# A change to a kernel

A Trainium2 kernel in raw Bass. Each change is traced through the code before it is run; then its result is given, and at the end why.

## The inputs

The reference program's inputs, by name, type and shape:

~~~text
L0_attn_a_x: float32 [1, 2048, 128]
L0_attn_a_w_attn: float32 [384, 128]
L0_attn_a_b_attn: float32 [384]
L0_attn_a_w_proj: float32 [128, 128]
L0_attn_a_b_proj: float32 [128]
L0_attn_b_q_w: float32 [128, 128]
L0_attn_b_q_b: float32 [128]
L0_attn_b_k_w: float32 [128, 128]
L0_attn_b_k_b: float32 [128]
L0_attn_b_v_w: float32 [128, 128]
L0_attn_b_v_b: float32 [128]
L0_attn_b_o_w: float32 [128, 128]
L0_attn_b_o_b: float32 [128]
L0_attn_b_qn_scale: float32 [128]
L0_attn_b_kn_scale: float32 [128]
L0_ffn_router_w: float32 [16, 128]
L0_ffn_correction_bias: float32 [16]
L0_ffn_gate_w: float32 [16, 128, 32]
L0_ffn_up_w: float32 [16, 128, 32]
L0_ffn_down_w: float32 [16, 32, 128]
L0_ffn_shared_gate_w: float32 [256, 128]
L0_ffn_shared_up_w: float32 [256, 128]
L0_ffn_shared_down_w: float32 [128, 256]
L1_attn_a_qkv: float32 [128, 3, 16, 64]
L1_attn_a_out_w: float32 [16, 64, 128]
L1_attn_a_rpe_bias: float32 [16, 256]
L1_attn_b_Wq: float32 [128, 128]
L1_attn_b_bq: float32 [128]
L1_attn_b_Wk: float32 [128, 128]
L1_attn_b_bk: float32 [128]
L1_attn_b_Wv: float32 [128, 128]
L1_attn_b_bv: float32 [128]
L1_attn_b_Wo: float32 [128, 128]
L1_attn_b_bo: float32 [128]
L1_ffn_Wg: float32 [128, 8]
L1_ffn_W1: float32 [8, 128, 512]
L1_ffn_b1: float32 [8, 512]
L1_ffn_W2: float32 [8, 512, 128]
L1_ffn_b2: float32 [8, 128]
~~~

## The kernel

This version passes the check below. Parts that the changes do not touch are left out, as marked.

~~~python
from contextlib import ExitStack
import numpy as np
import concourse.bass as bass
from concourse import mybir
F32 = mybir.dt.float32
BF16 = mybir.dt.bfloat16
I32 = mybir.dt.int32
U16 = mybir.dt.uint16
ALU = mybir.AluOpType
ACT = mybir.ActivationFunctionType
AX = mybir.AxisListType
T = 2048
NT = 16
# ... lines 14 to 19 left out
    def wait_ge(self, sem, value):
        if value > self.seen.get(sem.name, 0):
            self.e.wait_ge(sem, value)
            self.seen[sem.name] = value
class Ring:
    def __init__(self, size):
        self.size, self.head, self.live, self.at, self.over = size, 0, [], {}, {}
    def place(self, u, n):
        at = self.head if self.head + n <= self.size else 0
# ... lines 29 to 31 left out
        self.at[u], self.head = at, at + n
class TileOrder:
    def __init__(self, units, tiles, extras, space, bias):
        self.units, self.steps, self.no, self.kinds = units, [], {}, {}
        self.slot, self.before = {}, {}
        self.scored, self.turned = Ring(space[0]), Ring(space[1])
# ... lines 38 to 50 left out
        at = {"score": 0, "turn": 0, "close": 0, "shift": 0}
# ... lines 52 to 105 left out
        while True:
# ... lines 107 to 113 left out
            if kind == "score":
# ... lines 115 to 117 left out
                W = min(1024, 128 * (units[u][0] + 1) - 1024 * i)
# ... lines 119 to 194 left out
class GroupOrder:
    def __init__(self, units, pieces, extras, rings, space, prefer):
        self.units, self.steps, self.no, self.kinds = units, [], {}, {}
        self.slot, self.before = {}, {}
        self.evict, taken = {}, {"scalar": 0, "vector": 0}
        self.ring, self.ring_before, ring_of = {}, {}, []
        self.at = Ring(space)
# ... lines 202 to 210 left out
        last, at = None, {"score": 0, "turn": 0, "pv": 0, "mix": 0}
# ... lines 212 to 258 left out
        while at["mix"] < n:
# ... lines 260 to 271 left out
            if kind in ("score", "extra"):
# ... lines 273 to 276 left out
                if kind == "score":
                    u, i = step[1], step[3]
                    lo, hi = pieces(units[u][1])[i]
# ... lines 280 to 334 left out
def build(nc, a, out, stages):
    ctx = ExitStack()
    with ctx:
        A = ctx.enter_context(nc.sbuf_tensor("arena", [128, 53200], F32))
        PS = ctx.enter_context(nc.psum_tensor("ps", [128, 4096], F32))
        scr = {n: nc.dram_tensor(f"scr_{n}", [3, 128, T], BF16, kind="Internal").ap() for n in "qk"}
        by_head = {n: nc.dram_tensor(f"by_head_{n}", [16, k, 8, T], BF16, kind="Internal").ap() for n, k in (("q", 3), ("k", 5))}
# ... lines 342 to 344 left out
        def sem(name):
            return ctx.enter_context(nc.semaphore(name))
        def reg(at, n):
            return A[:, at:at + n]
        X = reg(0, 2048)
        HT = reg(2048, 2048)
        CST = reg(4096, 656)
        IDN, ONE, LST, BLK, PRE = (CST[:, 128 * i:128 * i + 128] for i in range(5))
        DEL = CST[:, 640:656]
        SM = reg(4880, 752)
        D0 = 5632
        def bank(b, n=512, o=0):
            return PS[:, 512 * b + o:512 * b + o + n]
        def tile(r, t):
            return r[:, 128 * t:128 * t + 128]
        def cols(r, c, n=512):
            return r[:, n * c:n * c + n]
# ... lines 362 to 364 left out
        x_ready = sem("x_ready")
        d_rpe, d_far, d_skew, d_skew_row, rpe_built = sem("d_rpe"), sem("d_far"), sem("d_skew"), sem("d_skew_row"), sem("rpe_built")
        ln_stats, ln_var, ln_eps, ln_sqrt = sem("ln_stats"), sem("ln_var"), sem("ln_eps"), sem("ln_sqrt")
        ln_rstd, ln_rows, ln_turned, ln_ht = sem("ln_rstd"), sem("ln_rows"), sem("ln_turned"), sem("ln_ht")
        qkv_made, qkv_biased = sem("qkv_made"), sem("qkv_biased")
        d_weights = sem("d_weights")
        stacked = [sem(f"stacked{i}") for i in range(7)]
# ... lines 372 to 402 stand in the diff
            e.dma_start(fend, CR[0:16, 129:130]).then_inc(d_far, 16)
# ... lines 404 to 407 left out
        def rpe_vector(e, w):
# ... lines 409 to 413 left out
            e.tensor_scalar(CU[0:16, 383:512], CU[0:16, 127:256], 0.0, CU[0:16, 382:383], ALU.mult, ALU.add).then_inc(rpe_built, 1)
            w.wait_ge(rpe_built, 3)
            e.tensor_copy(CR[0:16, :], CU[0:16, ::-1]).then_inc(rpe_built, 1)
        def start_sync(e, w):
            e.dma_start(by_tile(X), a["L0_attn_a_x"].rearrange("b (t p) c -> p (b t) c", p=128)).then_inc(d_x, 16)
# ... lines 419 to 427 left out
        def stage1():
            NF = [reg(D0 + 64 * t * (t + 1), 128 * (t + 1)) for t in range(NT)]
            AT = D0 + 17408
            space = (10112, 4992)
            ST = AT + sum(space)
            KS = reg(ST, 8192).bitcast(BF16)
            QS = [reg(ST + 8192 + 1024 * i, 1024).bitcast(BF16) for i in range(3)]
# ... lines 435 to 445 left out
            turned, evicted = sem("a_turned"), sem("a_evicted")
# ... lines 447 to 450 left out
            def qkv_sync(e, w):
# ... lines 452 to 465 left out
                for c in range(4):
                    for n, (_, j) in enumerate(terms):
                        at = 64 * (c % 2) + 8 * n
                        dst = KS[at:at + 8, :].rearrange("p (h c x) -> p h c x", h=16, c=2)[:, :, c // 2, :]
                        e.dma_start(dst, scr["k"][j].rearrange("(h d) x -> d h x", h=16)[:, :, 512 * c:512 * c + 512]).then_inc(d_k, 16)
            def split(e, w, n):
                i, j = n // 5, n % 5
                src = (k_t, q_t)[i] if j < 2 else rest
# ... lines 474 to 573 left out
            def sums_vector(e, w):
                w.wait_ge(evicted, 8)
                e.memset(cacc, 0.0).then_inc(f_carry, 1)
                for t in range(NT):
                    W = 128 * (t + 1)
# ... lines 579 to 603 left out
            def search_vector(e, w):
# ... lines 605 to 611 left out
                def settle(k, i):
                    lo, hi = edges(i)
# ... lines 614 to 650 left out
            def search_tensor(e, w):
# ... lines 652 to 654 left out
                for n, (k, i, t) in enumerate(counts):
                    W = 128 * (t + 1)
# ... lines 657 to 682 left out
            tiles = [t for x in pairs for t in x]
# ... lines 684 to 696 left out
            divided, flipped, added, placed = sem("a_divided"), sem("a_flipped"), sem("a_added"), sem("a_placed")
# ... lines 698 to 722 left out
            def scored_block(u, g):
                W = 128 * (units[u][0] + 1)
# ... lines 725 to 751 left out
            def attend_sync(e, w):
                for r, t in enumerate(tiles):
# ... lines 754 to 756 left out
                    for n, (i, _) in enumerate(terms):
                        for half in range(2):
                            at = 64 * half + 8 * n
                            dst = QS[r % 3][at:at + 8, :].rearrange("p (h x) -> p h x", h=16)
# ... lines 761 to 859 left out
            def attend_scalar(e, w):
                w.wait_ge(d_skew, 16)
                for step in plan.steps:
# ... lines 863 to 868 left out
                    if kind == "turn":
# ... lines 870 to 874 left out
                        W = 128 * blocks(units[u][0], kc)
                        src = PS[:, 512 * b:512 * b + 1024].rearrange("p (h x) -> p h x", h=2)[:, :, 0:W]
# ... lines 877 to 896 left out
            def attend_vector(e, w):
# ... lines 898 to 906 left out
                for step in plan.steps:
                    kind, u = step[:2]
                    if kind == "score":
                        g, i = step[2:]
                        t, k = units[u][0], plan.no[step]
                        lo, hi = 1024 * i, min(1024 * (i + 1), 128 * (t + 1))
# ... lines 913 to 986 left out
            def gpsimd(e, w):
                qkv_gpsimd(e, w)
# ... lines 989 to 996 stand in the diff
            RW = reg(o, 16); o += 16
            CB = reg(o, 16); o += 16
            HR = reg(o, 2048); o += 2048
            H = reg(o, 12288); o += 12288
# ... lines 1001 to 1003 left out
            EXP = [reg(o + 2048 * i, 2048) for i in range(4)]; o += 8192
            hv = H.rearrange("p (m n) -> p m n", m=6)
            v3 = lambda x: x.rearrange("p (t e) -> p t e", t=NT)
            sm = SM[:, 160:176]
# ... lines 1008 to 1010 left out
            ln = stage - 1
            def sync(e, w):
                w.wait_ge(x_ready, stage - 1)
                e.dma_start(W12, a["moe_w1"]).then_inc(moe["d_w"], 16)
                e.dma_start(WD.rearrange("p (k c) -> p k c", k=6), a["moe_w2"].rearrange("k p c -> p k c")).then_inc(moe["d_w"], 16)
                e.dma_start(RW, a["router_wT"]).then_inc(moe["d_w"], 16)
# ... lines 1017 to 1053 stand in the diff
                    w.wait_ge(moe["made"], 48 * r + 2 * k + 1)
# ... lines 1055 to 1060 stand in the diff
                    ins.then_inc(moe["routed"], 1)
                    done[0] += 1
# ... lines 1063 to 1070 left out
                w.wait_ge(moe["scored"], r + 1)
                step(e.tensor_tensor(v3(sb), v3(sco), CB.unsqueeze(1).to_broadcast([128, NT, 16]), ALU.add))
                yield
                for dst, x, y, op in ((h64(hi1), s4[:, :, 0], s4[:, :, 1], ALU.max), (h64(lo1), s4[:, :, 0], s4[:, :, 1], ALU.min),
# ... lines 1075 to 1078 left out
                    w.wait_ge(moe["routed"], done[0])
                    step(e.tensor_tensor(dst, x, y, op))
# ... lines 1081 to 1121 left out
                step(e.tensor_reduce(sm, v3(t1), AX.X, ALU.add))
                yield
                w.wait_ge(moe["routed"], done[0])
                step(e.tensor_scalar(sm, sm, 1e-20, None, ALU.add))
                yield
                w.wait_ge(moe["routed"], done[0])
                step(e.reciprocal(sm, sm))
                yield
                w.wait_ge(moe["routed"], done[0])
                step(e.tensor_tensor(v3(cmb), v3(t1), sm.unsqueeze(2).to_broadcast([128, NT, 16]), ALU.mult))
                assert done[0] == N_ROUTE * (r + 1), done
            def vector(e, w):
                w.wait_ge(x_ready, stage - 1)
                layernorm_vector(e, w, ln, HR)
                w.wait_ge(moe["d_w"], 64 * (r + 1))
                router = route(e, w)
                for k, (m_, c) in enumerate(pairs):
                    w.wait_ge(moe["made"], 48 * r + 2 * k + 2)
                    w.wait_ge(moe["gated"], 24 * r + k + 1)
                    e.tensor_tensor(hv[:, m_, 512 * c:512 * c + 512], bank((2 * k + 1) % 4), SG[k % 4], ALU.mult).then_inc(moe["hidden"], 1)
                    for _ in range(7):
# ... lines 1143 to 1159 stand in the diff
                    e.tensor_scalar(EXP[m_].rearrange("p (t e h) -> p t e h", t=NT, e=4),
                                    v3(cmb)[:, :, 4 * m_:4 * m_ + 4].unsqueeze(3).to_broadcast([128, NT, 4, 32]),
                                    1.0, 1.0, ALU.mult, ALU.mult).then_inc(moe["spread"], 1)
            return {"sync": sync, "tensor": tensor, "vector": vector, "scalar": scalar, "gpsimd": gpsimd}
        def stage3():
            hi = D0 + 30240
            VP = reg(hi, 8192); hi += 8192
            COT, SIT = reg(hi, 2048), reg(hi + 2048, 2048); hi += 4096
            W = reg(hi, 640); hi += 640
# ... lines 1169 to 1175 stand in the diff
            SK = [[reg(S[gr] + 2048 + 1024 * hp, 1024).bitcast(BF16) for hp in range(2)] for gr in range(4)]
            RS = 10
            o = D0 + 16384
            PTR = [reg(o + 1024 * i, 1024) for i in range(RS)]; o += 1024 * RS
            TMP = [reg(o, 512), reg(o + 512, 512)]; o += 1024
            ON = reg(o, 2048); o += 2048
            assert o <= D0 + 30240
            QT, KT = reg(S[3], 2048), reg(S[3] + 2048, 2048)
            splits = [("k", KT, 0, S[2], 2048), ("q", QT[:, 0:1024], 0, S[0], 1024), ("q", QT[:, 1024:2048], 1024, S[0] + 1536, 1024)]
# ... lines 1185 to 1193 stand in the diff
            scores, weighed, pv_made, ended, back, halves, placed = (sem("b_scores"), sem("b_weighed"), sem("b_pv_made"), sem("b_ended"), sem("b_back"),
                                                                    sem("b_halves"), sem("b_placed"))
# ... lines 1196 to 1200 left out
            extra = {4: [("more", 4)], 7: [("more", 5)], 41: [("more", 6)], 45: [("more", 7)],
# ... lines 1202 to 1219 left out
                    slabs.append(s)
            slab = {x: n for n, x in enumerate(slabs)}
# ... lines 1222 to 1228 stand in the diff
                e.dma_start(VB, a["L0_attn_b_v_b"].unsqueeze(0).to_broadcast([128, 128])).then_inc(d_w, 16)
                e.dma_start(XB, a["L0_attn_b_o_b"].unsqueeze(0).to_broadcast([128, 128])).then_inc(d_w, 16)
# ... lines 1231 to 1239 left out
                def load_q(gr, qh, landed):
                    x = slice(1024 * qh, 1024 * qh + 1024)
                    for g in range(4):
                        h, r = 4 * g + gr, 64 * (g % 2)
                        src = by_head["q"][h].rearrange("j d x -> (j d) x")
                        e.dma_start(SQ[gr][g // 2][r:r + 48, x], src[:, x].unsqueeze(0).to_broadcast([2, 24, 1024])).then_inc(landed, 16)
                        e.dma_start(SQ[gr][g // 2][r + 48:r + 64, x], src[0:16, x]).then_inc(landed, 16)
                def load_k(gr, landed):
                    for g in range(4):
                        h, r = 4 * g + gr, 64 * (g % 2)
                        src = bass.AP(by_head["k"].tensor, h * 40 * T + 8 * T, [[8 * T, 2], [T, 24], [1, T]])
                        e.dma_start(SK[gr][g // 2][r:r + 48, :], src).then_inc(landed, 16)
                        e.dma_start(SK[gr][g // 2][r + 48:r + 64, :], by_head["k"][h, 0:2].rearrange("j d x -> (j d) x")).then_inc(landed, 16)
                w.wait_ge(x_ready, 2)
# ... lines 1254 to 1266 left out
                    load_q(gr, 1, stacked[0 if gr == 0 else 3 + gr])
            def parts(s, j):
# ... lines 1269 to 1278 stand in the diff
                    w.wait_ge(weighed, 2 * x[1] + x[2] + 1)
                else:
                    by, k = {"more": (read, 2 * x[1] + 2), "back": (placed, x[1] + 1), "on": (on_copied, x[1] + 1), "proj": (on_added, x[1] + 1)}[x[0]]
# ... lines 1282 to 1292 stand in the diff
                    w.wait_ge(ln_ht, 8 + c + 1)
# ... lines 1294 to 1308 stand in the diff
                        free(w, slab[s])
                        project(s[1])
                    if s[0] == "v":
                        c = s[1]
                        w.wait_ge(ln_ht, 8 + c + 1)
                        if c < 2:
                            w.wait_ge(read, 8)
                        else:
                            w.wait_ge(v_biased, 4 * c - 4)
                        for t in range(4 * c, 4 * c + 4):
                            m = e.matmul(bank(6 + c % 2, 128, 128 * (t % 4)), tile(HT, t), W[:, 512:640], start=True, stop=True)
                        m.then_inc(v_made, 1)
                    if s[0] == "score":
                        u, kt, c = halfs[s[1]]
                        gr, qh = units[u]
                        for hp in range(2):
                            n = slab["score", s[1], hp]
# ... lines 1326 to 1353 left out
                    if s[0] == "back":
# ... lines 1355 to 1357 left out
                        for t in range(8):
                            m = e.transpose(PS[:, at(n) + 128 * t:at(n) + 128 * t + 128], OS[:, 128 * t:128 * t + 128], IDN)
                        m.then_inc(back, 1)
                    if s[0] == "on":
                        n = slab[s]
                        w.wait_ge(placed, 4 + 4 * (s[1] // 2))
                        free(w, n)
                        for t in range(4):
                            m = e.transpose(PS[:, at(n) + 128 * t:at(n) + 128 * t + 128], tile(ON, 4 * s[1] + t), IDN)
                        m.then_inc(on_turned, 1)
                    if s[0] == "proj":
                        n = slab[s]
                        w.wait_ge(on_copied, s[1] + 1)
                        free(w, n)
                        for t in range(4):
                            m = e.matmul(PS[:, at(n) + 128 * t:at(n) + 128 * t + 128], tile(HT, 4 * s[1] + t), WG, start=True, stop=True)
                        m.then_inc(on_made, 1)
            def scalar(e, w):
# ... lines 1376 to 1388 stand in the diff
                    w.wait_ge(scores, k + 1)
                    if k >= RS:
                        w.wait_ge(pv_made, (k - RS) // 2 + 1)
# ... lines 1392 to 1417 stand in the diff
                    if n >= 2:
                        w.wait_ge(roped, n - 1)
                    e.scalar_tensor_tensor(cols((QT, KT)[i], c), PS[:, place_of(n):place_of(n) + 512], COLS[:, 2 + 2 * i:3 + 2 * i], cols(COT, c), ALU.add, ALU.mult).then_inc(read, 1)
                    e.scalar_tensor_tensor(TMP[n % 2], PS[:, place_of(n) + 512:place_of(n) + 1024], COLS[:, 3 + 2 * i:4 + 2 * i], cols(SIT, c), ALU.add, ALU.mult).then_inc(read, 1)
                def add_pairs(n):
                    i, c = chunks[n]
                    dst = cols((QT, KT)[i], c)
                    w.wait_ge(read, 2 * n + 2)
                    e.tensor_tensor(dst, dst, TMP[n % 2], ALU.add).then_inc(roped, 1)
                def split(s):
                    _, src, _, _, width = splits[s]
                    rest = HN[:, 0:width]
                    if s == 0:
                        w.wait_ge(roped, 6)
                        w.wait_ge(ln_turned, 12)
# ... lines 1433 to 1435 left out
                    e.tensor_copy(parts(s, 0), src).then_inc(part, 1)
                    w.wait_ge(part, 4 * s + 1)
                    e.tensor_tensor(rest, src, parts(s, 0), ALU.subtract).then_inc(part, 1)
# ... lines 1439 to 1442 left out
                def divide(u):
                    gr, qh = units[u]
                    n = slab["back", u]
                    rows = PS[:, at(n):at(n) + 1024].rearrange("p (t g w) -> p t g w", t=8, g=4)
                    w.wait_ge(back, u + 1)
                    e.tensor_scalar(RS8, rows[:, :, :, 8], 1e-8, None, ALU.add).then_inc(halves, 1)
                    w.wait_ge(halves, 2 * u + 1)
                    e.reciprocal(RS8, RS8).then_inc(halves, 1)
                    w.wait_ge(halves, 2 * u + 2)
                    e.tensor_tensor(on5[:, 8 * qh:8 * qh + 8, :, gr, :], rows[:, :, :, 0:8], RS8.unsqueeze(3).to_broadcast([128, 8, 4, 8]), ALU.mult).then_inc(placed, 1)
                def take_on(c):
                    n = slab["on", c]
                    w.wait_ge(on_turned, c + 1)
                    e.tensor_copy(cols(HT, c), PS[:, at(n):at(n) + 512]).then_inc(on_copied, 1)
                def add_on(c):
                    n = slab["proj", c]
                    w.wait_ge(on_made, c + 1)
                    return e.tensor_tensor(cols(X, c), cols(X, c), PS[:, at(n):at(n) + 512], ALU.add)
# ... lines 1461 to 1464 left out
                        f(n + 1)
# ... lines 1466 to 1472 stand in the diff
                    add_pairs(n)
                split(0)
                split(1)
                e.tensor_tensor(by_tile(X), by_tile(X), XB.unsqueeze(1).to_broadcast([128, NT, 128]), ALU.add)
                for u in range(8):
# ... lines 1478 to 1488 left out
                    for c in range(2):
# ... lines 1490 to 1492 left out
                        e.tensor_copy(cols(OS, c), bank(6 + c)).then_inc(ended, 1)
# ... lines 1494 to 1497 left out
                add_on(3).then_inc(x_ready, 1)
            def gpsimd(e, w):
                e.memset(VP, 1.0).then_inc(zeroed, 1)
            return {"sync": sync, "tensor": tensor, "vector": vector, "scalar": scalar, "gpsimd": gpsimd}
        def stage5():
# ... lines 1503 to 1509 left out
            AT = o; o += 12288
# ... lines 1511 to 1517 stand in the diff
            v_evicted = {"scalar": sem("c_v_evicted_s"), "vector": sem("c_v_evicted_v")}
# ... lines 1519 to 1521 left out
            scores, biased, exped, turned = sem("c_scores"), sem("c_biased"), sem("c_exped"), sem("c_turned")
# ... lines 1523 to 1527 left out
            def pieces(t):
                W = 128 * (t + 1)
# ... lines 1530 to 1551 left out
            def sync(e, w):
# ... lines 1553 to 1559 left out
                for i in range(2):
                    rows = slice(64 * i, 64 * i + 64)
# ... lines 1562 to 1568 left out
            def free(w, step):
# ... lines 1570 to 1576 left out
                elif x[0] == "turn":
# ... lines 1578 to 1580 left out
                else:
                    k = plan.no[x]
                    if k % 4 < 2:
                        w.wait_ge(q_ready, 2 + 2 * (k // 4) + k % 4 + 1)
                    else:
# ... lines 1586 to 1596 stand in the diff
                def project(gr, k, o):
                    i, c = parts[k]
                    for q in range(2):
                        m = e.matmul(PS[:, o + 512 * q:o + 512 * q + 512], WV[:, 1024 * i + 128 * gr:1024 * i + 128 * gr + 128],
                                     HT[:, 1024 * c + 512 * q:1024 * c + 512 * q + 512], start=True, stop=True)
                    m.then_inc(projected, 1)
                w.wait_ge(v_evicted["scalar"], 16)
                w.wait_ge(v_evicted["vector"], 16)
                for k in range(4):
                    if k >= 2:
                        w.wait_ge(q_ready, k - 1)
                    project(0, k, 1024 * (k % 2))
                for step in plan.steps:
                    kind, u = step[:2]
                    gr, t = units[u] if u < len(units) else (None, None)
                    if kind == "score":
                        lo, hi = pieces(t)[step[3]]
# ... lines 1614 to 1623 left out
                    if kind == "turn":
# ... lines 1625 to 1629 left out
                        for g in range(2):
                            block = slot(u, t, g)
                            for b in range(nb):
                                for half in range(2):
                                    rows = slice(64 * half, 64 * half + 64)
# ... lines 1635 to 1657 left out
            def evict(e, w, u, kc, by):
                for half in range(2):
                    if plan.evict[u, kc, half][0] != by:
                        continue
                    w.wait_ge(turned, plan.count(("turn", u, kc)))
# ... lines 1663 to 1665 left out
                    W = 128 * min(4, units[u][1] + 1 - 4 * kc)
                    o = base(("turn", u, kc)) + 512 * half
                    dst, src = halves(plan.ring[u, kc])[:, half, 0:W], PS[:, o:o + W]
                    if by == "scalar":
                        e.copy(dst, src).then_inc(evicted_by["scalar"], 1)
                    else:
                        e.tensor_copy(dst, src).then_inc(evicted_by["vector"], 1)
            def take_q(e, w, gr, c, o):
# ... lines 1674 to 1676 left out
                e.tensor_scalar(QK5[gr % 2][0][:, 1024 * c:1024 * c + 1024], PS[:, o:o + 1024], 0.125, None, ALU.mult).then_inc(q_ready, 1)
            def take_k(e, w, gr, c, o):
                w.wait_ge(projected, 4 * gr + 2 + c + 1)
                if gr >= 2:
                    w.wait_ge(scores, 2 * last_score(16 * (gr - 1) - 1))
# ... lines 1682 to 1688 stand in the diff
                for c in range(2):
                    take_k(e, w, 0, c, 1024 * c)
                for step in plan.steps:
# ... lines 1692 to 1695 left out
                    if kind == "exp":
# ... lines 1697 to 1703 left out
                        e.activation(block, block, ACT.Exp, bias=mxs[:, col:col + 1], scale=-1.0, accum_out=sums(u)[:, g:g + 1]).then_inc(exped, 1)
                    if kind == "turn":
                        evict(e, w, *step[1:], "scalar")
                    if kind == "keep":
                        w.wait_ge(pv_made, plan.last_pv(u))
                        if u >= 2:
                            w.wait_ge(mixed, u - 1)
# ... lines 1711 to 1717 stand in the diff
                    e.tensor_copy(V[:, 512 * n:512 * n + 512], bank(n % 4)).then_inc(v_evicted["vector"], 1)
                for c in range(2):
                    take_q(e, w, 0, c, 1024 * c)
                w.wait_ge(v_made, 2 * NT)
                for i in range(2):
                    e.memset(WO[64 - 64 * i:128 - 64 * i, i, :], 0.0).then_inc(zeroed, 1)
                for step in plan.steps:
                    kind, u = step[:2]
                    gr, t = units[u] if u < len(units) else (None, None)
                    if kind == "score":
                        i = step[3]
                        ps = pieces(t)
                        lo, hi = ps[i]
                        for g in range(2):
# ... lines 1732 to 1736 left out
                            if over is not None:
                                w.wait_ge(turned, plan.last_turn(over))
# ... lines 1739 to 1779 left out
        def stage_ec(r, stage):
# ... lines 1781 to 1789 left out
            HR = reg(o, 2048); o += 2048
# ... lines 1791 to 1813 left out
            ln = stage - 1
# ... lines 1815 to 1837 left out
            def tensor(e, w):
# ... lines 1839 to 1847 left out
                def hidden(n):
# ... lines 1849 to 1961 left out
            def vector(e, w):
# ... lines 1963 to 2063 left out
                def scale(x):
                    w.wait_ge(ec["down"], f0 + x + 1)
                    w.wait_ge(ec["ready"], 4 * (f0 + x) + 4)
                    w.wait_ge(ec["scaled"], 2 * (f0 + x))
                    e.tensor_tensor(by_list(TY), by_list(bank(3 + x % 2)), tile(B2, x + 2).unsqueeze(1).to_broadcast([128, 4, 128]), ALU.add).then_inc(ec["scaled"], 1)
                    w.wait_ge(ec["scaled"], 2 * (f0 + x) + 1)
                    if f0 + x >= 2:
                        w.wait_ge(ec["d_added"], 64 * (f0 + x - 1))
                    e.tensor_tensor(by_list(Y[x % 2]), by_list(TY), GT[:, 4 * x:4 * x + 4].unsqueeze(2).to_broadcast([128, 4, 128]), ALU.mult).then_inc(ec["scaled"], 1)
# ... lines 2073 to 2134 left out
        def stage7():
# ... lines 2136 to 2140 left out
            HR = reg(o, 2048); o += 2048
# ... lines 2142 to 2144 left out
            d_w, made, biased = d_weights, sem("f7_made"), sem("f7_biased")
# ... lines 2146 to 2182 left out
            def vector(e, w):
# ... lines 2184 to 2201 left out
                e.tensor_tensor_reduce(M, K, V, 1.0, 0.0, ALU.mult, ALU.add, kv).then_inc(normed, 1)
                e.tensor_reduce(ks, K, AX.X, ALU.add).then_inc(normed, 1)
                w.wait_ge(normed, 2)
                e.tensor_scalar(V, Q, ks, 1e-6, ALU.mult, ALU.add).then_inc(normed, 1)
                w.wait_ge(normed, 3)
                e.reciprocal(V, V).then_inc(normed, 1)
                w.wait_ge(normed, 4)
                e.scalar_tensor_tensor(Q, Q, kv, V, ALU.mult, ALU.mult).then_inc(normed, 1)
                for c in range(4):
                    w.wait_ge(mixed, c + 1)
                    e.tensor_tensor(by_four(cols(G, c)), by_four(bank(c)), BO.unsqueeze(1).to_broadcast([128, 4, 128]), ALU.add).then_inc(outed, 1)
                    w.wait_ge(gelu, c + 1)
                    x = e.tensor_tensor(cols(X, c), cols(X, c), cols(G, c), ALU.add)
                x.then_inc(x_ready, 1)
# ... lines 2216 to 2222 stand in the diff
            w.wait_ge(x_ready, len(stages))
            e.dma_start(out.rearrange("b (t p) c -> p (b t) c", p=128), by_tile(X)).then_inc(d_out, 16)
# ... lines 2225 to 2258 left out
def constants():
# ... lines 2260 to 2264 left out
    inv = (1.0 / np.float32(10000.0) ** (np.arange(0, 8, 2, dtype=np.float32) / np.float32(8))).astype(np.float32)
# ... lines 2266 to 2303 left out
~~~

## The check

Each version is built for the chip and then run in the instruction-level simulator with its race detector on. The run must end, and the outputs must be finite and agree with the reference within bounds. A version can fail by a data race, a semaphore race, a deadlock, NaN or inf, wrong values, a read of memory that it has not written, or a refusal by the build. The simulator fills memory that was never written with NaN and refuses most reads of bytes that still belong to an earlier tile.

## Change 1, to the kernel above

~~~diff
--- before.py
+++ after.py
@@ -372,31 +372,70 @@
         ln_st = SM[:, 0:96].rearrange("p (t s) -> p t s", t=NT)
         ln_mv = SM[:, 96:128].rearrange("p (t s) -> p t s", t=NT)
         ln_sd, ln_rs = SM[:, 128:144], SM[:, 144:160]
-        def layernorm_vector(e, w, r, rows):
-            for t in range(NT):
+        LN_HEAD = SM[:, 192:224].rearrange("p (a t) -> p a t", a=2)
+        LN_ROOT = SM[:, 272:304].rearrange("p (a t) -> p a t", a=2)
+        LN_REC = SM[:, 304:336].rearrange("p (a t) -> p a t", a=2)
+        LN_INV = SM[:, 256:272]
+        rms, rms_rec = sem("b_rms"), sem("b_rms_rec")
+        ROWS3, ROWS5 = reg(50216, 2048), reg(42512, 2048)
+        def norm_moments(e, w, r, c):
+            tiles, four = range(4 * c, 4 * c + 4), slice(4 * c, 4 * c + 4)
+            for t in tiles:
                 e.bn_stats(ln_st[:, t, :], tile(X, t)).then_inc(ln_stats, 1)
-            for t in range(NT):
+            for t in tiles:
                 w.wait_ge(ln_stats, 16 * r + t + 1)
                 e.bn_aggr(ln_mv[:, t, :], ln_st[:, t, :]).then_inc(ln_var, 1)
-            w.wait_ge(ln_var, 16 * r + 16)
-            e.tensor_scalar(ln_sd, ln_mv[:, :, 1], 1e-5, None, ALU.add).then_inc(ln_eps, 1)
-            w.wait_ge(ln_sqrt, r + 1)
-            e.reciprocal(ln_rs, ln_sd).then_inc(ln_rstd, 1)
-            w.wait_ge(ln_rstd, r + 1)
-            for t in range(NT):
+            w.wait_ge(ln_var, 16 * r + 4 * c + 4)
+            if r != 2:
+                e.tensor_scalar(ln_sd[:, four], ln_mv[:, four, 1], 1e-5, None, ALU.add).then_inc(ln_eps, 1)
+                return
+            e.tensor_scalar(LN_HEAD[:, 0, four], ln_mv[:, four, 1], 1e-5, None, ALU.add).then_inc(rms, 1)
+            w.wait_ge(rms, 3 * c + 1)
+            e.reciprocal(LN_INV[:, four], LN_HEAD[:, 0, four]).then_inc(rms, 1)
+            w.wait_ge(rms, 3 * c + 2)
+            e.tensor_tensor(LN_HEAD[:, 1, four], LN_INV[:, four], ln_mv[:, four, 1], ALU.mult).then_inc(rms, 1)
+            w.wait_ge(rms, 3 * c + 3)
+            e.tensor_scalar(LN_HEAD[:, 1, four], LN_HEAD[:, 1, four], 1e-8, None, ALU.add).then_inc(ln_eps, 1)
+        def norm_rows(e, w, r, c, rows):
+            four = slice(4 * c, 4 * c + 4)
+            w.wait_ge(ln_sqrt, 4 * r + c + 1)
+            if r != 2:
+                e.reciprocal(ln_rs[:, four], ln_sd[:, four]).then_inc(ln_rstd, 1)
+            else:
+                e.reciprocal(LN_REC[:, :, four], LN_ROOT[:, :, four]).then_inc(rms_rec, 1)
+                w.wait_ge(rms_rec, c + 1)
+                e.tensor_tensor(ln_rs[:, four], LN_REC[:, 0, four], LN_REC[:, 1, four], ALU.mult).then_inc(ln_rstd, 1)
+            w.wait_ge(ln_rstd, 4 * r + c + 1)
+            for t in range(4 * c, 4 * c + 4):
                 e.tensor_scalar(tile(rows, t), tile(X, t), ln_mv[:, t, 0:1], ln_rs[:, t:t + 1], ALU.subtract, ALU.mult).then_inc(ln_rows, 1)
-        def layernorm_scalar(e, w, r):
-            w.wait_ge(ln_eps, r + 1)
-            e.activation(ln_sd, ln_sd, ACT.Sqrt).then_inc(ln_sqrt, 1)
+        def norm_root(e, w, r, c):
+            four = slice(4 * c, 4 * c + 4)
+            w.wait_ge(ln_eps, 4 * r + c + 1)
+            src, dst = (LN_HEAD[:, :, four], LN_ROOT[:, :, four]) if r == 2 else (ln_sd[:, four], ln_sd[:, four])
+            e.activation(dst, src, ACT.Sqrt).then_inc(ln_sqrt, 1)
+        def norm_turn(e, w, r, c, rows, b):
+            for t in range(4 * c, 4 * c + 4):
+                w.wait_ge(ln_rows, 16 * r + t + 1)
+                m = e.transpose(bank(b, 128, 128 * (t % 4)), tile(rows, t), IDN)
+            m.then_inc(ln_turned, 1)
+        def norm_take(e, w, r, c, b):
+            w.wait_ge(ln_turned, 4 * r + c + 1)
+            e.copy(cols(HT, c), bank(b)).then_inc(ln_ht, 1)
+        def layernorm_vector(e, w, r, rows):
+            norm_moments(e, w, r, 0)
             for c in range(4):
-                w.wait_ge(ln_turned, 4 * r + c + 1)
-                e.copy(cols(HT, c), bank(c)).then_inc(ln_ht, 1)
+                if c < 3:
+                    norm_moments(e, w, r, c + 1)
+                norm_rows(e, w, r, c, rows)
+        def layernorm_scalar(e, w, r, b=0):
+            norm_root(e, w, r, 0)
+            for c in range(4):
+                if c < 3:
+                    norm_root(e, w, r, c + 1)
+                norm_take(e, w, r, c, b + c)
         def layernorm_tensor(e, w, r, rows):
-            for t in range(NT):
-                w.wait_ge(ln_rows, 16 * r + t + 1)
-                m = e.transpose(bank(t // 4, 128, 128 * (t % 4)), tile(rows, t), IDN)
-                if t % 4 == 3:
-                    m.then_inc(ln_turned, 1)
+            for c in range(4):
+                norm_turn(e, w, r, c, rows, c)
         def rpe_sync(e, w):
             e.dma_start(RP[0:16, :], a["L1_attn_a_rpe_bias"]).then_inc(d_rpe, 16)
             w.wait_ge(rpe_built, 4)
@@ -989,8 +1028,8 @@
                 sums_gpsimd(e, w)
                 attend_gpsimd(e, w)
             return {"sync": sync, "tensor": tensor, "vector": vector, "scalar": scalar, "gpsimd": gpsimd}
-        moe = {n: sem(f"m_{n}") for n in ("d_w", "logits", "scored", "routed", "made", "gated", "hidden", "spread", "turned", "scaled", "summed")}
-        def stage_moe(r, stage):
+        moe = {n: sem(f"m_{n}") for n in ("d_w", "logits", "scored", "routed", "made", "gated", "hidden", "spread", "turned", "scaled", "summed", "added")}
+        def stage_moe(r, stage, next_rows):
             o = D0
             W12 = reg(o, 1536); o += 1536
             WD = reg(o, 768); o += 768
@@ -1017,37 +1056,56 @@
                 e.dma_start(CB, a["L0_ffn_correction_bias"].unsqueeze(0).to_broadcast([128, 16])).then_inc(moe["d_w"], 16)
             def tensor(e, w):
                 w.wait_ge(x_ready, stage - 1)
-                layernorm_tensor(e, w, ln, HR)
+                norm_turn(e, w, ln, 0, HR, 4)
                 w.wait_ge(moe["d_w"], 64 * (r + 1))
-                for t in range(NT):
-                    w.wait_ge(ln_ht, 4 * ln + t // 4 + 1)
-                    m = e.matmul(bank(4, 16, 16 * t), tile(HT, t), RW, start=True, stop=True)
-                m.then_inc(moe["logits"], 1)
+                shared = [(t, m_) for t in range(NT) for m_ in (4, 5)]
                 for k, (m_, c) in enumerate(pairs):
+                    w.wait_ge(ln_ht, 4 * ln + c + 1)
                     for half in range(2):
                         b = (2 * k + half) % 4
                         if k >= 2:
                             w.wait_ge(moe["gated" if half == 0 else "hidden"], 24 * r + k - 1)
                         e.matmul(bank(b), tile(W12, m_ + 6 * half), cols(HT, c), start=True, stop=True).then_inc(moe["made"], 1)
-                n = 0
-                for c in range(4):
+                    if k < 3:
+                        norm_turn(e, w, ln, k + 1, HR, 5 + k)
+                    if k == 3:
+                        for t in range(NT):
+                            m = e.matmul(bank(4, 16, 16 * t), tile(HT, t), RW, start=True, stop=True)
+                        m.then_inc(moe["logits"], 1)
+                    if k >= 8:
+                        t = k - 8
+                        w.wait_ge(moe["scored"], r + 1)
+                        w.wait_ge(moe["hidden"], 24 * r + 4 + t // 4 + 1)
+                        for m_ in (4, 5):
+                            e.matmul(bank(4 + t // 4, 128, 128 * (t % 4)), hv[:, m_, 128 * t:128 * t + 128], tile(WD, m_), start=(m_ == 4), stop=False)
+                def turn(c):
                     for m_ in range(4):
+                        n = 4 * c + m_
                         w.wait_ge(moe["spread"], 4 * r + m_ + 1)
-                        if n >= 3:
-                            w.wait_ge(moe["scaled"], 16 * r + n - 2)
+                        w.wait_ge(moe["hidden"], 24 * r + 24)
+                        if c:
+                            w.wait_ge(moe["scaled"], 16 * r + n - 3)
                         for t in range(4 * c, 4 * c + 4):
-                            m = e.transpose(bank(5 + n % 3, 128, 128 * (t % 4)), tile(EXP[m_], t), IDN)
+                            m = e.transpose(bank(m_, 128, 128 * (t % 4)), tile(EXP[m_], t), IDN)
                         m.then_inc(moe["turned"], 1)
-                        n += 1
-                    w.wait_ge(moe["hidden"], 24 * r + 24)
+                def routed(c):
                     w.wait_ge(moe["scaled"], 16 * r + 4 * c + 4)
                     for t in range(4 * c, 4 * c + 4):
-                        for m_ in range(6):
-                            m = e.matmul(bank(c, 128, 128 * (t % 4)), hv[:, m_, 128 * t:128 * t + 128], tile(WD, m_), start=(m_ == 0), stop=(m_ == 5))
+                        for m_ in range(4):
+                            m = e.matmul(bank(4 + c, 128, 128 * (t % 4)), hv[:, m_, 128 * t:128 * t + 128], tile(WD, m_), start=False, stop=(m_ == 3))
                     m.then_inc(moe["summed"], 1)
+                turn(0)
+                for c in range(4):
+                    if c < 3:
+                        turn(c + 1)
+                    if c == 3:
+                        norm_turn(e, w, stage, 0, next_rows, 4)
+                    routed(c)
+                for c in (1, 2):
+                    norm_turn(e, w, stage, c, next_rows, 4 + c)
             def scalar(e, w):
                 w.wait_ge(x_ready, stage - 1)
-                layernorm_scalar(e, w, ln)
+                layernorm_scalar(e, w, ln, 4)
                 w.wait_ge(moe["logits"], r + 1)
                 e.activation(sco, bank(4, 256), ACT.Sigmoid).then_inc(moe["scored"], 1)
                 for k, (m_, c) in enumerate(pairs):
@@ -1055,6 +1113,13 @@
                     if k >= 4:
                         w.wait_ge(moe["hidden"], 24 * r + k - 3)
                     e.activation(SG[k % 4], bank(2 * k % 4), ACT.Silu).then_inc(moe["gated"], 1)
+                w.wait_ge(moe["made"], 48 * r + 48)
+                norm_root(e, w, stage, 0)
+                norm_root(e, w, stage, 1)
+                norm_take(e, w, stage, 0, 4)
+                norm_root(e, w, stage, 2)
+                norm_take(e, w, stage, 1, 5)
+                norm_take(e, w, stage, 2, 6)
             def route(e, w):
                 done = [N_ROUTE * r]
                 def step(ins):
@@ -1143,17 +1208,32 @@
                         next(router, None)
                 for _ in router:
                     pass
-                n = 0
-                for c in range(4):
+                def scale(c):
                     for m_ in range(4):
                         dst = hv[:, m_, 512 * c:512 * c + 512]
-                        w.wait_ge(moe["turned"], 16 * r + n + 1)
+                        w.wait_ge(moe["turned"], 16 * r + 4 * c + m_ + 1)
                         w.wait_ge(moe["hidden"], 24 * r + 24)
-                        e.tensor_tensor(dst, dst, bank(5 + n % 3), ALU.mult).then_inc(moe["scaled"], 1)
-                        n += 1
+                        e.tensor_tensor(dst, dst, bank(m_), ALU.mult).then_inc(moe["scaled"], 1)
+                def add(c):
                     w.wait_ge(moe["summed"], 4 * r + c + 1)
-                    v = e.tensor_tensor(cols(X, c), cols(X, c), bank(c), ALU.add)
-                v.then_inc(x_ready, 1)
+                    v = e.tensor_tensor(cols(X, c), cols(X, c), bank(4 + c), ALU.add)
+                    if c == 3:
+                        v.then_inc(x_ready, 1)
+                        return
+                    v.then_inc(moe["added"], 1)
+                    w.wait_ge(moe["added"], 3 * r + c + 1)
+                    norm_moments(e, w, stage, c)
+                scale(0)
+                scale(1)
+                add(0)
+                scale(2)
+                norm_rows(e, w, stage, 0, next_rows)
+                add(1)
+                scale(3)
+                norm_rows(e, w, stage, 1, next_rows)
+                add(2)
+                norm_rows(e, w, stage, 2, next_rows)
+                add(3)
             def gpsimd(e, w):
                 w.wait_ge(moe["routed"], N_ROUTE * (r + 1))
                 for m_ in range(4):
@@ -1169,7 +1249,8 @@
             WG, VB, XB = (reg(hi + 128 * i, 128) for i in range(3)); hi += 384
             COLS = reg(hi, 6); hi += 8
             OS = reg(hi, 1024); hi += 1024
-            HN = reg(hi, 2048); hi += 2048
+            HN = ROWS3
+            assert hi == 50216; hi += 2048
             assert hi <= 52608
             S = [D0 + 4096 * gr for gr in range(4)]
             SQ = [[reg(S[gr] + 1024 * hp, 1024).bitcast(BF16) for hp in range(2)] for gr in range(4)]
@@ -1185,9 +1266,8 @@
             vp4 = VP.rearrange("p (t h w) -> p t h w", t=NT, h=16)
             on5 = ON.rearrange("p (t g r w) -> p t g r w", t=NT, g=4, r=4)
             RS8 = SM[:, 224:256].rearrange("p (t g) -> p t g", t=8)
-            ve, ms, inv = SM[:, 160:176], SM[:, 176:192], SM[:, 256:272]
-            root, rec, fac, warm = SM[:, 272:304], SM[:, 304:336], SM[:, 336:352], SM[:, 352:353]
-            d_w, rms, w_scaled, zeroed = d_weights, sem("b_rms"), sem("b_w_scaled"), sem("b_zeroed")
+            warm = SM[:, 352:353]
+            d_w, w_scaled, zeroed = d_weights, sem("b_w_scaled"), sem("b_zeroed")
             made, read, roped = sem("b_made"), sem("b_read"), sem("b_roped")
             v_made, v_biased = sem("b_v_made"), sem("b_v_biased")
             part, kept = sem("b_part"), sem("b_kept")
@@ -1222,7 +1302,7 @@
             def at(n):
                 return 1024 * (n % 3)
             def place_of(n):
-                return (2048, 3072)[n % 2] if n < 4 else at(slab["more", n])
+                return 1024 * n if n < 4 else at(slab["more", n])
             def sync(e, w):
                 e.dma_start(W, a["s3_wT"]).then_inc(d_w, 16)
                 e.dma_start(WG, a["s3_oT"]).then_inc(d_w, 16)
@@ -1269,10 +1349,7 @@
                 return reg(splits[s][3] + splits[s][4] // 2 * j, splits[s][4] // 2).bitcast(BF16)
             def free(w, n):
                 if n < 3:
-                    if n < 2:
-                        w.wait_ge(ln_ht, 12)
-                    else:
-                        w.wait_ge(read, 6)
+                    w.wait_ge(read, 2 * n + 2)
                     return
                 x = slabs[n - 3]
                 if x[0] == "score":
@@ -1282,11 +1359,6 @@
                     w.wait_ge(by, k)
             def tensor(e, w):
                 w.wait_ge(x_ready, 2)
-                def turn_rows(c):
-                    for t in range(4 * c, 4 * c + 4):
-                        w.wait_ge(ln_rows, 32 + t + 1)
-                        m = e.transpose(bank(c, 128, 128 * (t % 4)), tile(HN, t), IDN)
-                    m.then_inc(ln_turned, 1)
                 def project(n):
                     i, c = chunks[n]
                     w.wait_ge(w_scaled, 2)
@@ -1294,15 +1366,10 @@
                     for j in range(2):
                         m = e.matmul(PS[:, place_of(n) + 512 * j:place_of(n) + 512 * j + 512], W[:, 128 * (2 * i + j):128 * (2 * i + j) + 128], cols(HT, c), start=True, stop=True)
                     m.then_inc(made, 1)
-                turn_rows(0)
-                turn_rows(1)
-                project(0)
-                project(1)
-                turn_rows(2)
-                turn_rows(3)
-                w.wait_ge(read, 2)
-                project(2)
-                w.wait_ge(read, 4)
+                for n in range(3):
+                    project(n)
+                norm_turn(e, w, 2, 3, HN, 7)
+                w.wait_ge(ln_ht, 12)
                 project(3)
                 for s in steps:
                     if s[0] == "more":
@@ -1376,13 +1443,10 @@
                 w.wait_ge(d_w, 176)
                 for i in range(2):
                     e.activation(W[:, 256 * i:256 * i + 256], W[:, 256 * i:256 * i + 256], ACT.Copy, scale=COLS[:, i:i + 1]).then_inc(w_scaled, 1)
-                w.wait_ge(ln_eps, 3)
-                e.activation(root, SM[:, 160:192], ACT.Sqrt).then_inc(ln_sqrt, 1)
-                w.wait_ge(ln_sqrt, 3)
-                e.activation(warm, root[:, 0:1], ACT.Sigmoid)
-                for c in range(4):
-                    w.wait_ge(ln_turned, 8 + c + 1)
-                    e.copy(cols(HT, c), bank(c)).then_inc(ln_ht, 1)
+                norm_root(e, w, 2, 3)
+                w.wait_ge(ln_sqrt, 12)
+                e.activation(warm, LN_ROOT[:, 0, 0:1], ACT.Sigmoid)
+                norm_take(e, w, 2, 3, 7)
                 for k in range(512):
                     m, hp = divmod(k, 2)
                     n = slab["score", m, hp]
@@ -1392,26 +1456,8 @@
                     e.activation(PTR[k % RS], PS[:, at(n):at(n) + 1024], ACT.Sigmoid, scale=float(1 / np.sqrt(8.0))).then_inc(weighed, 1)
             def vector(e, w):
                 w.wait_ge(x_ready, 2)
-                for t in range(NT):
-                    e.bn_stats(ln_st[:, t, :], tile(X, t)).then_inc(ln_stats, 1)
-                for t in range(NT):
-                    w.wait_ge(ln_stats, 32 + t + 1)
-                    e.bn_aggr(ln_mv[:, t, :], ln_st[:, t, :]).then_inc(ln_var, 1)
-                w.wait_ge(ln_var, 48)
-                e.tensor_scalar(ve, ln_mv[:, :, 1], 1e-5, None, ALU.add).then_inc(rms, 1)
-                w.wait_ge(rms, 1)
-                e.reciprocal(inv, ve).then_inc(rms, 1)
-                w.wait_ge(rms, 2)
-                e.tensor_tensor(ms, inv, ln_mv[:, :, 1], ALU.mult).then_inc(rms, 1)
-                w.wait_ge(rms, 3)
-                e.tensor_scalar(ms, ms, 1e-8, None, ALU.add).then_inc(ln_eps, 1)
-                w.wait_ge(ln_sqrt, 3)
-                e.reciprocal(rec, root).then_inc(rms, 1)
-                w.wait_ge(rms, 4)
-                e.tensor_tensor(fac, rec[:, 0:16], rec[:, 16:32], ALU.mult).then_inc(ln_rstd, 1)
-                w.wait_ge(ln_rstd, 3)
-                for t in range(NT):
-                    e.tensor_scalar(tile(HN, t), tile(X, t), ln_mv[:, t, 0:1], fac[:, t:t + 1], ALU.subtract, ALU.mult).then_inc(ln_rows, 1)
+                norm_moments(e, w, 2, 3)
+                norm_rows(e, w, 2, 3, HN)
                 def turn_pairs(n):
                     i, c = chunks[n]
                     w.wait_ge(made, n + 1)
@@ -1466,7 +1512,7 @@
                 w.wait_ge(zeroed, 1)
                 for t in range(NT):
                     w.wait_ge(v_made, t // 4 + 1)
-                    e.scalar_tensor_tensor(vp4[:, t, :, 0:8], bank(6 + t // 4 % 2, 128, 128 * (t % 4)).rearrange("p (h w) -> p h w", h=16), root[:, 16 + t:17 + t],
+                    e.scalar_tensor_tensor(vp4[:, t, :, 0:8], bank(6 + t // 4 % 2, 128, 128 * (t % 4)).rearrange("p (h w) -> p h w", h=16), LN_ROOT[:, 1, t:t + 1],
                                            VB.rearrange("p (h w) -> p h w", h=16), ALU.mult, ALU.add).then_inc(v_biased, 1)
                 for n in (4, 5):
                     turn_pairs(n)
@@ -1511,7 +1557,8 @@
             PTR = o; o += 4096
             TMP = o; o += 256
             ACC = reg(o, 36); o += 36
-            HR = reg(PTR - 6144, 2048)
+            HR = ROWS5
+            assert AT <= 42512 and 44560 <= PTR
             assert o <= 53200, o
             mxs = SM[:, 160:288]
             d_w, d_out, zeroed, v_made = d_weights, sem("c_d_out"), sem("c_zeroed"), sem("c_v_made")
@@ -1586,11 +1633,11 @@
                         w.wait_ge(k_ready, 2 + 2 * (k // 4) + k % 4 - 1)
             def tensor(e, w):
                 w.wait_ge(x_ready, 4)
-                layernorm_tensor(e, w, 4, HR)
+                norm_turn(e, w, 4, 3, HR, 7)
                 w.wait_ge(d_w, 208)
                 for n in range(2 * NT):
                     t, c = divmod(n, 2)
-                    w.wait_ge(ln_ht, 16 + max(t // 4, min(n, 3)) + 1)
+                    w.wait_ge(ln_ht, 16 + t // 4 + 1)
                     if n >= 4:
                         w.wait_ge(v_evicted["vector" if n % 2 else "scalar"], n // 2 - 1)
                     e.matmul(bank(n % 4), tile(HT, t), WV[:, 2048 + 512 * c:2560 + 512 * c], start=True, stop=True).then_inc(v_made, 1)
@@ -1682,7 +1729,8 @@
                 e.copy(QK5[gr % 2][1][:, 1024 * c:1024 * c + 1024], PS[:, o:o + 1024]).then_inc(k_ready, 1)
             def scalar(e, w):
                 w.wait_ge(x_ready, 4)
-                layernorm_scalar(e, w, 4)
+                norm_root(e, w, 4, 3)
+                norm_take(e, w, 4, 3, 7)
                 for n in range(0, 2 * NT, 2):
                     w.wait_ge(v_made, n + 1)
                     e.copy(V[:, 512 * n:512 * n + 512], bank(n % 4)).then_inc(v_evicted["scalar"], 1)
@@ -1711,7 +1759,8 @@
                         e.copy(kept_sums(u), bank(6 + u % 2, 128)).then_inc(kept, 1)
             def vector(e, w):
                 w.wait_ge(x_ready, 4)
-                layernorm_vector(e, w, 4, HR)
+                norm_moments(e, w, 4, 3)
+                norm_rows(e, w, 4, 3, HR)
                 w.wait_ge(d_w, 208)
                 for n in range(1, 2 * NT, 2):
                     w.wait_ge(v_made, n + 1)
@@ -2216,7 +2265,7 @@
             def by_four(r):
                 return r.rearrange("p (t c) -> p t c", t=4)
             return {"sync": sync, "tensor": tensor, "vector": vector, "scalar": scalar}
-        table = {1: stage1, 2: lambda: stage_moe(0, 2), 3: stage3, 4: lambda: stage_moe(1, 4),
+        table = {1: stage1, 2: lambda: stage_moe(0, 2, ROWS3), 3: stage3, 4: lambda: stage_moe(1, 4, ROWS5),
                  5: stage5, 6: lambda: stage_ec(0, 6), 7: stage7, 8: lambda: stage_ec(1, 8)}
         programs = [start] + [table[s]() for s in stages]
         def ended(e, w):
~~~

### Trace

1. Hunks in order.
 - Norm helpers: split into chunks of four tiles. `ln_eps`, `ln_sqrt` and `ln_rstd` now count four per norm. New SM slices are 192:224, 256:272, 272:304 and 304:336, plus `ROWS3` and `ROWS5`.
 - MoE tensor: norm transposes go to banks 4 to 7 and are interleaved with the up-projections in banks 0 to 3. Logits move to `k == 3`. Shared blocks 4 and 5 are accumulated early into banks 4 to 7. `turn` uses banks 0 to 3, `routed` uses banks 4 to 7, and the next norm's chunks 0 to 2 follow.
 - MoE scalar: `layernorm_scalar(e, w, ln, 4)`, and three chunks of the next norm at the tail.
 - MoE vector: `scale`/`add` interleaved with the next norm's moments and rows, with semaphore `added`.
 - Stage 3: only chunk 3 of its norm remains, `place_of` is `1024 * n`, `free` changes, and `LN_ROOT` replaces `root`.
 - Stage 5: only chunk 3 of its norm remains, in bank 7, with rows in `ROWS5`.
 - Table: passes `next_rows`.

2. Norm counts. Does every norm still raise what the next expects? Norm r raises `ln_eps` once per chunk, so chunk c is count 4r+c+1. For r=1, c=0 the wait in `norm_root` is 5, after norm 0 raised 4. Norm 2 raises chunks 0 to 2 in stage 2 (9 to 11) and chunk 3 in stage 3 (12), and stage 3's `w.wait_ge(ln_sqrt, 12)` fits. `rms` rises three per chunk and the waits are 3c+1 to 3c+3. These counts agree.

3. Row buffers. `hi` sums as 35872+8192=44064, +4096=48160, +640=48800, +384=49184, +8=49192, +1024=50216, so the assert on `HN` holds. `ROWS3` ends at 52264, below 53200. `ROWS5` is checked by `assert AT <= 42512 and 44560 <= PTR`; the value of `AT` is in lines left out. The top of the MoE arena depends on lines 1001 to 1003, also left out.

4. MoE layernorm against the up-projections, stage 2 (r=0, ln=1). The tensor queue runs `norm_turn(e, w, ln, 0, HR, 4)`, which raises `ln_turned` to 5, and then the weight wait.
 - k=0: wait `ln_ht` for its chunk, matmuls into banks 0 and 1 (`made` 1 and 2), then `norm_turn(..., 1, HR, 5)`, raising `ln_turned` to 6.
 - k=1: matmuls into banks 2 and 3 (`made` 3 and 4), then chunk 2 into bank 6, raising `ln_turned` to 7.
 - k=2: before its first matmul the code meets `if k >= 2: w.wait_ge(moe["gated" if half == 0 else "hidden"], 24 * r + k - 1)`. For half 0 that is `gated >= 1`.
 Chunk 3's transposes come only after these matmuls (`if k < 3: norm_turn(e, w, ln, k + 1, HR, 5 + k)`), and the logits only at k=3.

5. Can `gated` reach 1 by then? The printed increment is `e.activation(SG[k % 4], bank(2 * k % 4), ACT.Silu).then_inc(moe["gated"], 1)`, in the scalar program. Its order before that line is as follows.
 - `layernorm_scalar(e, w, ln, 4)`: roots 0 and 1, take 0, root 2, take 1, root 3, take 2, take 3.
 - Take 3 is `w.wait_ge(ln_turned, 4 * r + c + 1)` with r=1, c=3, hence 8.
 - Then `w.wait_ge(moe["logits"], r + 1)`, the Sigmoid, and only then the loop over `pairs`.
 The scalar queue therefore stops at `ln_turned >= 8` while the count is 7. The eighth increment stands behind the tensor queue's `gated >= 1`. Tensor waits for scalar and scalar waits for tensor.

6. Could something break the cycle? The question is whether the wait is really emitted. The wrapper emits when `value > self.seen.get(sem.name, 0)`; here 1 > 0, since tensor has waited on `gated` nowhere earlier. Could `pairs` matter? Its definition is left out, but the `gated` wait depends on k alone. The worst order only stops the queue sooner, at an `ln_ht` wait for a chunk not yet turned. Could a matmul or transpose be pulled ahead? The Trainium skill's TensorE page allows only LDWEIGHTS to move ahead, with matmuls in program order, and a wait in the stream holds what follows. Nothing else raises `ln_turned` from 7. Even without take 3, `logits >= 1` comes from k=3, which is also behind the same wait. So two independent cycles stand on every schedule.

7. How the old text avoided it: all four norm chunks and the logits were issued before the loop over `pairs`, so the scalar engine reached its Silu with only `made` outstanding. The diff moved the producers behind the bank-reuse wait and left the scalar order as it was.

8. Shared-expert accumulation. For t=0 the matmuls into bank 4, columns 0 to 127, use `start=(m_ == 4)`, then m_=5 adds. For t=1 the m_=4 matmul has `start=True` in the same bank, columns 128 to 255. The Trainium skill's PSUM page says a starting matmul clears the written bits of the whole 2 KiB bank on the quadrants it writes, so the bits of columns 0 to 127 are clear again. After t=3 only columns 384 to 511 keep theirs. `routed(0)` then uses `start=False` for m_=0 on t=0, which overwrites the shared sums instead of adding. Three tiles of every four would lose blocks 4 and 5. That is a second fault, but execution never reaches it.

9. Does the shared step read H in time? `hidden >= 24r + 4 + t//4 + 1` suits an order that does blocks 4 and 5 first; `pairs` is not shown, so this stays undecided.

10. MoE tail. `turn(0)` to banks 0 to 3 waits for `hidden` 24, so the up-projections there have been consumed. `turn(c)` for c=1, m_=0 waits `scaled` 16r+1, the reader of bank 0. Transposes of next-norm chunk 0 into bank 4 follow `ln_rows`, which vector raises after `add(0)` read bank 4. The tensor queue meets them at c=3 before `routed(3)`. The vector queue issues `norm_rows(0)` before `add(1)`, and `routed(1)` and `routed(2)` precede, so no cycle appears there.

11. Stage 3 start. `project(0..2)` uses banks 0 to 5, each after `ln_ht` for its own chunk; chunk 3 goes to bank 7 and is taken before `project(3)`, whose place is banks 6 and 7, by `w.wait_ge(ln_ht, 12)`. This is ordered.

12. Weighing. The circular wait at k=2 of the first MoE stage is certain, needs no unseen line, and comes before the PSUM overwrite of step 8. Forecast: the first MoE stage stops with tensor at `gated >= 1` and scalar at `ln_turned >= 8`, a deadlock.

Verdict before the run: it deadlocks (chance of passing: 2 in 100).

### Result

The version deadlocked.

~~~text
DeadlockException: Deadlock detected!
simulate(): machine quiescent with 46 timeline(s) still parked — deadlock:
  core 0 I-12049: parked on SemWait { wait: SyncWait { sync_type: semaphore, id: 115, ant_name: Some("ln_turned"), wait_mode: sem_ge_imm, wait_value: Some(8), wait_reg: None }, receive_overhead_ns: 8 }
  core 0 I-29644: parked on SemWait { wait: SyncWait { sync_type: semaphore, id: 134, ant_name: Some("m_gated"), wait_mode: sem_ge_imm, wait_value: Some(1), wait_reg: None }, receive_overhead_ns: 29 }
[cut]
~~~

## Trying a fix

Steps 4 and 5 found it: `ln_turned` 8 is the scalar queue's parked wait, `m_gated` 1 the tensor queue's at `k == 2`. Chunk 3's turn and the logits must precede that wait. Step 8's repeated `start` in banks 4 to 7 is mended too. The message is cut.

~~~diff
--- before.py
+++ after.py
@@ -1067,7 +1067,9 @@
                             w.wait_ge(moe["gated" if half == 0 else "hidden"], 24 * r + k - 1)
                         e.matmul(bank(b), tile(W12, m_ + 6 * half), cols(HT, c), start=True, stop=True).then_inc(moe["made"], 1)
-                    if k < 3:
+                    if k < 2:
                         norm_turn(e, w, ln, k + 1, HR, 5 + k)
-                    if k == 3:
+                    if k == 1:
+                        norm_turn(e, w, ln, 3, HR, 7)
+                        w.wait_ge(ln_ht, 4 * ln + 4)
                         for t in range(NT):
                             m = e.matmul(bank(4, 16, 16 * t), tile(HT, t), RW, start=True, stop=True)
@@ -1078,5 +1080,5 @@
                         w.wait_ge(moe["hidden"], 24 * r + 4 + t // 4 + 1)
                         for m_ in (4, 5):
-                            e.matmul(bank(4 + t // 4, 128, 128 * (t % 4)), hv[:, m_, 128 * t:128 * t + 128], tile(WD, m_), start=(m_ == 4), stop=False)
+                            e.matmul(bank(4 + t // 4, 128, 128 * (t % 4)), hv[:, m_, 128 * t:128 * t + 128], tile(WD, m_), start=(m_ == 4 and t % 4 == 0), stop=False)
                 def turn(c):
                     for m_ in range(4):
~~~

Everything up to the Sigmoid now needs only norm chunks and `ln_ht`, so the first Silu can raise `gated` before `k == 2` needs it. One `start` per bank leaves the shared sums' written bits set for `routed`. The main risk is the left-out order of `pairs`: the `hidden` wait fits only if blocks 4 and 5 come first, as is likely. Left-out lines of stages 3 and 5 may also hide a race. Chance of passing: 72 in 100.

The patched version stopped with an error in the simulator.

~~~text
RuntimeError: I-29833: start=False matmul into ps outside an open accumulation group in that PSUM bank (none started, already stopped, or the data belongs to another group): missing start=True?
~~~

### A second try, on top of the first

The deadlock is gone, and the first patch fell short on the PSUM accumulation. The message refuses matmul I-29833, a `start=False` write to `ps` with no open group in its bank, and offers three reasons. The first patch left one `start` per bank, at `m_ == 4` of the first tile, so all four tiles of banks 4 to 7 share one group. `routed` still says `stop=(m_ == 3)`: the first tile's fourth matmul closes that group, and the next tile's `m_ == 0` matmul, also `start=False`, meets "already stopped". Counting on from the parked I-29644 puts I-29833 at about this boundary, far past the shared matmuls. The repair tried here keeps the group open to the bank's last routed matmul; a new `start` would clear written bits and lose the shared sums.

~~~diff
--- before.py
+++ after.py
@@ -1095,5 +1095,5 @@
                     for t in range(4 * c, 4 * c + 4):
                         for m_ in range(4):
-                            m = e.matmul(bank(4 + c, 128, 128 * (t % 4)), hv[:, m_, 128 * t:128 * t + 128], tile(WD, m_), start=False, stop=(m_ == 3))
+                            m = e.matmul(bank(4 + c, 128, 128 * (t % 4)), hv[:, m_, 128 * t:128 * t + 128], tile(WD, m_), start=False, stop=(m_ == 3 and t % 4 == 3))
                     m.then_inc(moe["summed"], 1)
                 turn(0)
~~~

Each of banks 4 to 7 now has one `start` and one `stop`, with only the group's own matmuls between them. `add` reads after `summed`, which the stopping matmul raises, and the next transposes come later still. The run has yet to show the MoE tail and the norms handed to stages 3 and 5, where left-out lines could hide a count, a race or a space clash. Chance of passing: 77 in 100.

The patched version passed the check.

The last run passes: it confirms the whole patch, but no hunk alone, and it was not run on a chip. The patch cures the cycle and the lost sums, and gives up placing chunk 3's turn and the logits after `k == 2`. "needs only norm chunks and `ln_ht`" leaves out `w.wait_ge(moe["d_w"], 64 * (r + 1))`. The first forecast guessed at the left-out `pairs`. The second try moves only the `stop` flag: it satisfies the simulator's group rule, while both cures are in the first try.

## Why change 1 failed

A queue may wait for a buffer only when everything that this same queue must supply, directly or through other engines, before the buffer is freed is issued ahead of that wait. This comes from the code's semaphore waits and program order. Before the change, the norm turns and the logits stood ahead of the loop over `pairs`. A chip would hang too (not run): the Trainium skill's hang page names unsatisfiable waits as a cause, and step 6 gives the ordering rule.

The accumulation had further faults, of which the first try's run showed the one in `stop`. For `start`, the rule is step 8's: while the sums of several tiles in one bank and on the same quadrants are unfinished together, only the first matmul issued among them may carry it. For `stop`, the simulator refused this kernel's `start=False` matmul in a bank whose group was closed, so here the flag belongs on the bank's last routed matmul. On trn2 hardware the last-matmul flag has no observable effect, so a chip would not meet the refusal itself. The old kernel ran all six `m_` blocks of one tile together, from `start=(m_ == 0)` to `stop=(m_ == 5)`, so neither rule was strained.

The trace in hindsight. Steps 4 and 5 decided it. Step 6 is false in "two independent cycles": the `ln_turned` and `logits` cycles share the one tensor wait on `gated`.

Step 8's second fault is real by the PSUM rule it quotes, though no run showed it: the deadlock came first, and the first try mended `start` along with it. The trace did not look at `stop=(m_ == 3)`, which closes a bank's group at its first tile; the first try missed it as well, and its run showed it.

Step 3 left `AT` open; the version built and ran, so its assert held. Step 9's `hidden` wait rested on the unseen `pairs`; it stands unchanged in the patched version, which the simulator accepted. Step 11 also rested on the unseen `chunks` for which chunk each projection takes.

To carry over. When producer work is moved into a software-pipelined loop, find the first trip with a buffer-reuse wait. Check that whatever the waiting queue itself must supply before the other engine, in its own program order, can raise that semaphore is issued ahead of that wait. When the sums of several tiles in one bank and on the same quadrants are unfinished together, put `start` only on the first matmul of them all and, for the simulator, `stop` only on the last.
